# A change to a kernel

A Trainium2 kernel in raw Bass. Each change is traced through the code before it is run; then its result is given, and at the end why.

## The inputs

The reference program's inputs, by name, type and shape:

~~~text
L0_attn_x: float32 [1, 2048, 512]
L0_attn_ln1_g: float32 [512]
L0_attn_ln1_b: float32 [512]
L0_attn_ln2_g: float32 [512]
L0_attn_ln2_b: float32 [512]
L0_attn_tm_g: float32 [512]
L0_attn_tm_b: float32 [512]
L0_attn_time_decay: float32 [512]
L0_attn_time_first: float32 [512]
L0_attn_Wk: float32 [512, 512]
L0_attn_Wv: float32 [512, 512]
L0_attn_Wr: float32 [512, 512]
L0_attn_Wo: float32 [512, 512]
L0_attn_bo: float32 [512]
L0_attn_cm_g: float32 [512]
L0_attn_cm_b: float32 [512]
L0_attn_Wck: float32 [512, 2048]
L0_attn_Wcv: float32 [2048, 512]
L0_attn_Wcr: float32 [512, 512]
L0_ffn_gate_w: float32 [512, 32]
L0_ffn_e_bias: float32 [32]
L0_ffn_Wu: float32 [32, 512, 256]
L0_ffn_Wd: float32 [32, 256, 512]
L0_ffn_Wsu: float32 [512, 1024]
L0_ffn_Wsd: float32 [1024, 512]
~~~

## The kernel

This version passes the check below. Parts that the changes do not touch are left out, as marked.

~~~python
import concourse.bass as bass
from concourse import mybir
from contextlib import ExitStack
F = mybir.dt.float32
R = mybir.dt.float32r
HALF = mybir.dt.float16
I32 = mybir.dt.int32
U32 = mybir.dt.uint32
ALU = mybir.AluOpType
ACT = mybir.ActivationFunctionType
AX = mybir.AxisListType.X
P = 128
T, H = 2048, 512
NT = T // P
BT = 4
NB = NT // BT
BLK = BT * P
C = H // P
CI = 2048
NCI = CI // P
SI = 1024
NSI = SI // P
E, EI, TOPK, GROUPS = 32, 256, 4, 4
ROUTE_SCALE = 2.5
EPS_OUT, EPS_IN = 1e-5, 1e-12
SLOT_TILES = T * TOPK // P + E
GROUP = 8
# ... lines 28 to 30 left out
assert E == 1 << OWNER_BITS and GROUP == 1 << GROUP_BITS and SLOT_TILES % GROUP == 0
KB = 1024
SBUF0 = 16512
class Steps:
    def __init__(self, engine, sem, base=0):
        self.engine, self.sem, self.base, self.k = engine, sem, base, 0
# ... lines 37 to 40 left out
    def sync(self, apart=False):
        (wait_apart if apart else type(self.engine).wait_ge)(self.engine, self.sem, self.base + self.k)
def wait_apart(engine, sem, value):
    engine.wait_ge(sem, value)
    engine.nop(nofuse=True)
def program(nc, a, out, scratch):
    ctx = ExitStack()
    sem_names = {}
    def sem(name):
        if name not in sem_names:
            sem_names[name] = ctx.enter_context(nc.semaphore(name))
        return sem_names[name]
# ... lines 53 to 59 stand in the diff
        h_d = scratch("h_d", [T, H])
# ... lines 61 to 68 stand in the diff
        sbc = at("sbc", [P, H], F, 201.5)
        tf = at("tf", [P, C], F, 203.5)
        omtf = at("omtf", [P, C], F, 203.53125)
        ages = at("ages", [P, NT], F, 203.5625)
        mean0 = at("mean0", [P, NT], F, 203.625)
        rstd0 = at("rstd0", [P, NT], F, 203.6875)
        zrow = at("zrow", [P, H], HALF, 203.75)
        nsc = at("nsc", [P, 16, BT], F, 204.75)
        nsci = at("nsci", [P, 2, BT], I32, 205)
# ... lines 78 to 80 left out
        wck = [at(f"wck_{s}", [P, C, CI], R, 32 * n) for n, s in enumerate(("hi", "lo"))]
        wcr = [at(f"wcr_{s}", [P, C, H], R, 64 + 8 * n) for n, s in enumerate(("hi", "lo"))]
# ... lines 83 to 91 left out
        mixT = [at(f"mixT_{s}", [P, C, BLK], R, 140.25 + 8 * n) for n, s in enumerate(("hi", "lo"))]
        zo = at("zo", [P, 2, H], F, 156.25)
        wr = [at(f"wr_{s}", [P, C, H], R, 160.25 + 8 * n) for n, s in enumerate(("hi", "lo"))]
# ... lines 95 to 106 left out
        xcT = [at(f"xcT_{s}", [P, C, BLK + 1], R, 136 + 8.0625 * n) for n, s in enumerate(("hi", "lo"))]
        rc = at("rc", [P, BT, H], F, 152.5)
        ra = at("ra", [P, 2, BLK], F, 160.5)
        ksp = [at(f"ksp_{s}", [P, 2, BLK], R, 164.5 + 4 * n) for n, s in enumerate(("hi", "lo"))]
        hT = [at(f"hT_{c}", [P, 2, BLK], R, kb) for c, kb in enumerate((172.5, 176.5, 196, 186))]
        gw = [at(f"gw_{s}", [P, C, E], R, 180.5 + 0.5 * n) for n, s in enumerate(("hi", "lo"))]
        gwf = at("gwf", [P, C, E], F, 181.5)
        sgT = at("sgT", [E, BLK], F, 182)
        tmp = at("tmp", [P, BT, H], F, 186)
        scores = at("scores", [P, NT, E], F, 194)
        wsu = [at(f"wsu_{s}", [P, C, SI], R, 16 * n) for n, s in enumerate(("hi", "lo"))]
        wsd = [at(f"wsd_{s}", [P, NSI, H], R, 32 + 16 * n) for n, s in enumerate(("hi", "lo"))]
# ... lines 119 to 122 left out
        big = [at(f"big{n}", [P, NT, E], F, kb) for n, kb in enumerate((186, 188, 190, 192, 196, 198))]
        cmp4 = at("cmp4", [P, E, E], F, 186)
        hot_p = at("hot_p", [P, 2, NT, P], HALF, 172.5)
        hot_q = at("hot_q", [P, 2, NT, SLOT_TILES], HALF, 152.5)
        iota_p = at("iota_p", [P, P], F, 180.5)
        iota_q = at("iota_q", [P, SLOT_TILES], F, 181)
        token = at("token", [P, NT], F, 181.375)
        four = at("four", [P, NT], F, 181.4375)
        before = at("before", [P, GROUPS, GROUPS], F, 181.5)
        top8 = at("top8", [P, NT, 8], F, 181.5625)
        ebias = at("ebias", [P, E], F, 182.0625)
        small = at("small", [P, 8, NT * GROUPS], F, 182.1875)
        smi = at("smi", [P, 2, NT * GROUPS], I32, 184.1875)
        slot_i = at("slot_i", [P, TOPK, NT], I32, 184.6875)
        share = at("share", [P, TOPK, NT], F, 184.9375)
        ends_i = at("ends_i", [P, E], I32, 185.1875)
# ... lines 139 to 144 stand in the diff
        xT4 = at("xT4", [P, 2, C * P], F, 0)
        a4 = at("a4", [P, 2, EI], F, 8)
# ... lines 147 to 156 stand in the diff
        def rsqrt(dve, st, v, y):
            half, t = nsci[:, 0], nsc[:, 15]
            st.do(nc.vector.tensor_scalar(half, v.bitcast(I32), 1, None, ALU.logical_shift_right))
            st.sync()
            st.do(nc.vector.tensor_scalar(nsci[:, 1], half, -1.0, float(0x5F3759DF), ALU.mult, ALU.add))
            st.sync()
            st.do(nc.vector.tensor_copy(y, nsci[:, 1].bitcast(F)))
            for _ in range(3):
# ... lines 165 to 169 left out
                st.do(nc.vector.scalar_tensor_tensor(out=y, in0=t, scalar=1.5, in1=y, op0=ALU.add, op1=ALU.mult))
# ... lines 171 to 175 left out
        def stats(dve, st, src, eps):
# ... lines 177 to 182 left out
            st.do(nc.vector.tensor_scalar(nsc[:, 1], bna[:, :, 1], eps, None, ALU.add))
            st.sync()
        def dve_norms_a(dve, b):
# ... lines 186 to 189 left out
            mean_b, rstd_b = mean0[:, bass.ds(b * BT, BT)], rstd0[:, bass.ds(b * BT, BT)]
# ... lines 191 to 196 left out
            st.do(nc.vector.tensor_scalar(nsc[:, 3], nsc[:, 3], EPS_IN, None, ALU.add))
# ... lines 198 to 201 left out
            assert st.k == NORM_A, (st.k, NORM_A)
        def dve_norms_b(dve, b):
            st = Steps(dve, sem("s1_dve"), b * S1 + NORM_A)
            for j in range(BT):
                i = nc.vector.scalar_tensor_tensor(out=x1[:, j], in0=xb[:, j], scalar=bna[:, j, 0:1],
                                                   in1=g1b[:, 0], op0=ALU.subtract, op1=ALU.mult)
                i.then_inc(sem("x_free"), 1) if j == BT - 1 else st.do(i)
            dve.wait_ge(sem("x_free"), b + 2)
            for j in range(BT):
                st.do(nc.vector.scalar_tensor_tensor(out=x1[:, j], in0=x1[:, j], scalar=nsc[:, 4, j:j + 1],
                                                     in1=g1b[:, 1], op0=ALU.mult, op1=ALU.add))
# ... lines 213 to 215 left out
            for j in range(BT):
                st.do(nc.vector.scalar_tensor_tensor(out=x1[:, j], in0=x1[:, j], scalar=bna[:, j, 0:1],
                                                     in1=g1b[:, 2], op0=ALU.subtract, op1=ALU.mult))
            st.sync()
            dve.wait_ge(sem("m_done"), b + 1)
            for j in range(BT):
                nc.vector.scalar_tensor_tensor(out=xln[:, j], in0=x1[:, j], scalar=nsc[:, 2, j:j + 1],
                                               in1=g1b[:, 3], op0=ALU.mult, op1=ALU.add).then_inc(sem("xln_in"), 1)
            dve.wait_ge(sem("xln_in"), b * BT + BT)
            assert st.k == NORM_B, (st.k, NORM_B)
        def dve_mix(dve, b):
            for c in range(C):
                dve.wait_ge(sem("xt_in"), b * C + c + 3)
                nc.vector.scalar_tensor_tensor(out=mx[:, c], in0=xlnT[:, c, 0:BLK], scalar=omtf[:, c:c + 1],
                                               in1=mx[:, c], op0=ALU.mult, op1=ALU.add).then_inc(sem("mix_in"), 1)
# ... lines 231 to 233 left out
        def stage1_vector(dve):
# ... lines 235 to 238 left out
            nc.vector.tensor_scalar(omtf[:], tf[:], -1.0, 1.0, ALU.mult, ALU.add).then_inc(sem("omtf"), 1)
# ... lines 240 to 261 left out
            nc.vector.tensor_tensor(sbc[:], bank[5][:], bob[:], ALU.add).then_inc(sem("sbc_in"), 1)
# ... lines 263 to 275 left out
        def act_decay(act, b):
            wait_apart(act, sem("m_done"), b + 1)
            for j in range(BT):
                nc.scalar.activation(dec[:, j], tdb[:], ACT.Exp,
                                     scale=ages[:, bass.ds(b * BT + j, 1)]).then_inc(sem("dec_in"), 1)
# ... lines 281 to 284 left out
        def act_block1(act, b, last=False):
# ... lines 286 to 310 left out
        def stage1_gpsimd(pool):
            nc.gpsimd.memset(ident[:], 0.0).then_inc(sem("cst"), 1)
            nc.gpsimd.memset(onesq[:], 1.0).then_inc(sem("cst"), 1)
            nc.gpsimd.memset(zrow[:], 0.0).then_inc(sem("cst"), 1)
            pool.wait_ge(sem("cst"), 3)
            nc.gpsimd.affine_select(out=ident[:], in_=ident[:], compare_op=ALU.not_equal, fill=1.0, base=0,
                                    pattern=[[-1, P]], channel_multiplier=1).then_inc(sem("cst"), 1)
            nc.gpsimd.affine_select(out=tri[:], in_=onesq[:], compare_op=ALU.is_gt, fill=0.0, base=0,
                                    pattern=[[1, P]], channel_multiplier=-1).then_inc(sem("cst"), 1)
            nc.gpsimd.iota(ages[:], [[-P, NT]], base=T - 1, channel_multiplier=-1,
                           allow_small_or_imprecise_dtypes=True).then_inc(sem("ages_in"), 1)
            pool.sem_inc(sem("mixlo_in"), 4)
            pool.wait_ge(sem("whi"), 1)
            nc.gpsimd.tensor_tensor(wr[1][:].rearrange("p c n -> p (c n)"), raw[:],
                                    wr[0][:].rearrange("p c n -> p (c n)"), ALU.subtract).then_inc(sem("wlo"), 1)
            with pool.Fori(0, NB) as b:
                wait_apart(pool, sem("whi"), 2 * b + 2)
                nc.gpsimd.tensor_tensor(wck[1][:, bass.ds(b, 1)].rearrange("p a n -> p (a n)"), raw[:],
                                        wck[0][:, bass.ds(b, 1)].rearrange("p a n -> p (a n)"),
                                        ALU.subtract).then_inc(sem("wlo"), 1)
                for c in range(C):
                    pool.wait_ge(sem("mixhi_in"), b * C + c + 1)
                    nc.gpsimd.tensor_tensor(mixT[1][:, c], mx[:, c], mixT[0][:, c],
                                            ALU.subtract).then_inc(sem("mixlo_in"), 1)
                pool.wait_ge(sem("whi"), 2 * b + 3)
                nc.gpsimd.tensor_tensor(stage[:, :, 1], raw[:].rearrange("p (c n) -> p c n", c=C),
                                        stage[:, :, 0], ALU.subtract).then_inc(sem("wlo"), 1)
            pool.wait_ge(sem("whi"), 2 * NB + 2)
            nc.gpsimd.tensor_tensor(wcr[1][:].rearrange("p c n -> p (c n)"), raw[:],
                                    wcr[0][:].rearrange("p c n -> p (c n)"), ALU.subtract).then_inc(sem("wlo"), 1)
        def pe_block1(pe, b, last=False):
# ... lines 342 to 354 left out
            i.then_inc(sem("m_fin" if last else "m_done"), 1)
# ... lines 356 to 415 left out
        def sync_tokens(sp, b):
            wait_apart(sp, sem("x_free"), b + 1)
            sp.dma_start(xb[:], x_rows[bass.ds(b, 1)].rearrange("a p j d -> p (a j) d")).then_inc(sem("x_in"), 16)
        def sync_block1(sp, b, tokens=False, last=False):
            wait_apart(sp, sem("wlo"), 2 * b + 2)
            sp.dma_start(raw[:].rearrange("p (c n) -> p c n", c=C),
                         wcv_rows[bass.ds(b, 1)].rearrange("a p c n -> p (a c) n")).then_inc(sem("raw_in"), 16)
# ... lines 423 to 427 left out
            else:
                sp.dma_start(raw[:], wck_rows[bass.ds(b + 1, 1)].rearrange("a p n -> p (a n)")).then_inc(sem("raw_in"), 16)
# ... lines 430 to 433 left out
            for j in range(BT):
                wait_apart(sp, sem("z_free"), b * BT + j + 3)
                sp.dma_start(z_d[bass.ds((b * BT + j) * P, P)], zo[:, j % 2]).then_inc(sem(f"zo_st{j % 2}"), 16)
# ... lines 437 to 495 left out
        def dve_lo_xc(dve, b):
            for c in range(C):
                dve.wait_ge(sem("hiT_in"), b * C + c + 1)
                nc.vector.tensor_tensor(xcT[1][:, c, 1:BLK + 1], bank[6 + c % 2][:], xcT[0][:, c, 1:BLK + 1],
                                        ALU.subtract).then_inc(sem("loT_in"), 1)
        def dve_tail_a(dve, b):
            dve.wait_ge(sem("vc_done"), 2 + NCI * (b + 1))
# ... lines 503 to 505 left out
        def dve_tail_b(dve, b):
            st = Steps(dve, sem("tail_dve"), b * TAIL)
            dve.wait_ge(sem("u_in"), 4 + b * BT + BT)
            for j in range(BT):
                nc.vector.tensor_tensor(xx(b, j), xx(b, j), hb[:, j], ALU.add).then_inc(sem("xp_in"), 1)
# ... lines 511 to 513 left out
            for j in range(BT):
                nc.vector.tensor_scalar(hb[:, j], xx(b, j), bna[:, j, 0:1], nsc[:, 2, j:j + 1],
                                        ALU.subtract, ALU.mult).then_inc(sem("h_in"), 1)
            dve.wait_ge(sem("h_in"), b * BT + BT)
            assert st.k == TAIL, (st.k, TAIL)
        def dve_lo_h(dve, b):
            for c in range(C):
                dve.wait_ge(sem("hiTH_in"), b * C + c + 1)
                nc.vector.tensor_tensor(hT[c][:, 1], bank[6 + c % 2][:], hT[c][:, 0],
                                        ALU.subtract).then_inc(sem("loTH_in"), 1)
        def stage2_vector(dve, front):
# ... lines 525 to 530 left out
            nc.vector.tensor_tensor(gw[1][:], gwf[:], gw[0][:], ALU.subtract).then_inc(sem("gwlo"), 1)
# ... lines 532 to 551 left out
        def act_hi_xc(act, b, first=False):
# ... lines 553 to 567 left out
        def act_inner(act, n, i):
            act.wait_ge(sem("kc_in"), n + 1)
# ... lines 570 to 576 left out
        def act_router(act, b, i):
            if i == TH_AT:
                act_hi_h(act, b)
            if i == TH_AT + 1:
                act.wait_ge(sem("lg_in"), b + 1)
                nc.scalar.activation(sgT[:], bank[5][0:E], ACT.Sigmoid).then_inc(sem("sg_in"), 1)
# ... lines 583 to 591 left out
        def act_block2(act, b, first=False, last=False):
# ... lines 593 to 608 left out
        def pool_inner(pool, n, i):
            pool.wait_ge(sem("khi_in"), n + 1)
            nc.gpsimd.tensor_tensor(ksp[1][:, i % 2], ra[:, i % 2], ksp[0][:, i % 2],
                                    ALU.subtract).then_inc(sem("klo_in"), 1)
# ... lines 613 to 616 left out
        def pe_inner_up(pe, n, i, weights, rhs):
            pe.wait_ge(sem("kc_free"), n + 1)
            split_product(bank[4 + i % 2][:], lambda s, c: weights[s][:, c, i * P:(i + 1) * P],
                          rhs, C).then_inc(sem("kc_in"), 1)
# ... lines 621 to 662 left out
        def pe_scores(pe, b):
            wait_apart(pe, sem("sg_in"), b + 1)
            for j in range(BT):
                m = nc.tensor.transpose(bank[6][:, j * E:(j + 1) * E], sgT[:, j * P:(j + 1) * P], ident[0:E, 0:E])
            m.then_inc(sem("tsc_in"), 1)
        def pe_block2(pe, b, first=False):
# ... lines 669 to 682 left out
            def down(i):
# ... lines 684 to 686 left out
                pe_inner_down(pe, b * NCI + i, i, NCI - 1, lambda s: vring[:, i % 4, s * H:(s + 1) * H])
            def up(i):
                pe_inner_up(pe, b * NCI + i, i, wck, lambda s, c: xcT[s][:, c, 0:BLK])
            for i in range(NCI):
                pe_inner(pe, b - 1, i, b * NCI + i, up, down, not first, b * BT + BT)
            down(NCI - 2)
            down(NCI - 1)
        def stage2_tensor(pe):
            pe.wait_ge(sem("wlo"), 2 * NB + 2)
            pe_block2(pe, 0, first=True)
            pe.wait_ge(sem("gwlo"), 1)
            with pe.Fori(1, NB) as b:
                pe_block2(pe, b)
        hT_rows = hT_d.rearrange("b p s c t -> b c p s t")
        def sp_tail2(sp, b):
            wait_apart(sp, sem("xp_in"), b * BT + BT)
            sp.dma_start(xp_rows[bass.ds(b, 1)].rearrange("a p j d -> p (a j) d"),
                         f1[:, bass.ds(b & 1, 1)].rearrange("p a j d -> p (a j) d")).then_inc(sem("xp_st"), 16)
            wait_apart(sp, sem("h_in"), b * BT + BT)
            sp.dma_start(h_rows[bass.ds(b, 1)].rearrange("a p j d -> p (a j) d"), hb[:]).then_inc(sem("h_st"), 16)
        def sp_hT(sp, b):
            for c in range(C):
                wait_apart(sp, sem("loTH_in"), 8 + b * C + c + 1)
                sp.dma_start(hT_rows[bass.ds(b, 1), c].rearrange("a p s t -> p (a s) t"),
                             hT[c][:].bitcast(F)).then_inc(sem("ht_st"), 16)
        def sp_block2(sp, b, first=False, last=False):
            def ring(i):
                n = b * NCI + i
# ... lines 715 to 722 stand in the diff
            for i in range(4):
                ring(i)
            if not first:
                sp_tail2(sp, b - 1)
                if not last:
                    wait_apart(sp, sem("xp_st"), 16 * b)
                    sp.dma_start(f1[:, bass.ds((b + 1) & 1, 1)].rearrange("p a j d -> p (a j) d"),
                                 x_rows[bass.ds(b + 1, 1)].rearrange("a p j d -> p (a j) d")).then_inc(sem("x2_in"), 16)
            ring(4)
            if not first:
                sp_hT(sp, b - 1)
            for i in range(5, NCI):
                ring(i)
        def stage2_sync(sp):
# ... lines 737 to 743 stand in the diff
            sp.wait_ge(sem("zo_st0"), 32 * NB + 16)
            sp.wait_ge(sem("zo_st1"), 32 * NB + 16)
            sp.wait_ge(sem("sbc_in"), 1)
            sp.wait_ge(sem("wst"), 16 * NB + 16)
            sp_block2(sp, 0, first=True)
            with sp.Fori(1, NB - 1) as b:
                sp_block2(sp, b)
            sp_block2(sp, NB - 1, last=True)
        N3 = NB * NCI
        BETWEEN_AT = 2
        def pe_block3(pe, b, router=False, between=None):
# ... lines 755 to 763 left out
            rhs = lambda s, c: hTb[:, bass.ds(b & 1, 1), s, c].rearrange("p a t -> p (a t)")
# ... lines 765 to 773 left out
        def pe_counts(pe):
            pe.wait_ge(sem("sel_in"), 1)
            sel = big[3][:].rearrange("p n e -> p (n e)")
            nc.tensor.matmul(bank[6][:], tri[:], sel, start=True, stop=True)
            nc.tensor.matmul(bank[7][:], onesq[:], sel, start=True, stop=True).then_inc(sem("cnt_in"), 1)
# ... lines 779 to 785 stand in the diff
        def stage3_tensor(pe):
            pe_block3(pe, 0, router=True)
            pe_block3(pe, 1, between=pe_counts)
            pe_block3(pe, 2, between=lambda pe: pe_ids(pe, (0, 1)))
            pe_block3(pe, 3, between=lambda pe: pe_ids(pe, (2, 3)))
# ... lines 791 to 795 left out
        def act_hi3(act, *parts):
            for which, k in parts:
                act.wait_ge(sem(f"raw3_in{k % 2}"), 32 * (k // 2) + 32)
                act.wait_ge(sem("kc_in"), N3)
                dst, src = part3(0, which, k)
                nc.scalar.activation(dst, src, ACT.Copy).then_inc(sem("w3hi"), 1)
        def lo3(engine, ops, *parts):
            for which, k in parts:
                engine.wait_ge(sem("w3hi"), ORDER3.index((which, k)) + 1)
                hi, src = part3(0, which, k)
                ops.tensor_tensor(part3(1, which, k)[0], src, hi, ALU.subtract).then_inc(sem(f"ws{which}_lo{k // 2}"), 1)
        def act_block3(act, b, router=False):
# ... lines 808 to 816 left out
            act.wait_ge(sem("bs_st"), 16 * b + 16)
            for j in range(BT):
                nc.scalar.activation(so[:, j], bank[j][:], ACT.Copy).then_inc(sem("sh_in"), 1)
        def stage3_scalar(act):
            act_hi3(act, *ORDER3[:4])
            act_block3(act, 0, router=True)
            with act.Fori(1, NB) as b:
                act_block3(act, b)
        def pool_numbers(pool):
            pool.wait_ge(sem("sc_in"), NB)
            nc.gpsimd.iota(iota_p[:], [[1, P]], base=0, channel_multiplier=0, allow_small_or_imprecise_dtypes=True)
# ... lines 828 to 833 stand in the diff
                                    pattern=[[1, GROUPS], [-1, GROUPS]], channel_multiplier=0).then_inc(sem("num_in"), 1)
        def pool_block3(pool, b, first=False, last=False):
            for i in range(NSI):
                pool_inner(pool, N3 + b * NSI + i, i)
                if first and i < 4:
                    lo3(pool, nc.gpsimd, ORDER3[4 + i])
                if first and i == TH_AT + 2:
                    pool_numbers(pool)
            if last:
                first_gathers(pool)
            wait_apart(pool, sem("xps_in"), 16 * b + 16)
            for j in range(BT):
                pool.wait_ge(sem("sh_in"), b * BT + j + 1)
                nc.gpsimd.tensor_tensor(so[:, j], so[:, j], xps[:, j], ALU.add).then_inc(sem("bs_in"), 1)
        def stage3_gpsimd(pool):
            pool_block3(pool, 0, first=True)
            with pool.Fori(1, NB - 1) as b:
                pool_block3(pool, b)
            pool_block3(pool, NB - 1, last=True)
# ... lines 853 to 864 left out
        def load(sp, e, s):
            sp.dma_start(wu4[:, s].rearrange("p (c n) -> p c n", c=C),
                         wu_rows[bass.ds(e, 1)].rearrange("a p c i -> p (a c) i")).then_inc(sem(f"w4_in{s}"), 16)
            sp.dma_start(wd4[:, s].rearrange("p (c n) -> p c n", n=H),
                         wd_rows[bass.ds(e, 1)].rearrange("a p c i -> p (a c) i")).then_inc(sem(f"w4_in{s}"), 16)
# ... lines 870 to 878 left out
        def stage3_sync(sp):
# ... lines 880 to 896 left out
            for b in range(NB):
                if b + 2 < NB:
                    sp.wait_ge(sem("kc_in"), N3 + (b + 1) * NSI)
# ... lines 900 to 906 left out
                sp.dma_start(base_rows[b], so[:]).then_inc(sem("bs_st"), 16)
# ... lines 908 to 911 left out
        def routing_vector(dve):
            st = Steps(dve, sem("route"))
            v = nc.vector
            def run(instruction):
                st.do(instruction)
                st.sync()
# ... lines 918 to 948 left out
            tt(g8, g8, small[:, 1].unsqueeze(2).to_broadcast([P, NT * GROUPS, 8]), ALU.mult)
# ... lines 950 to 952 left out
            fourth = per_tile(top8[:, :, TOPK - 1])
            tt(wa, sfc, fourth, ALU.is_gt)
            tt(wb, sfc, fourth, ALU.is_equal)
            flat = lambda m: m.rearrange("p n e -> p (n e)")
            ones_row = onesq[:, 0:1].to_broadcast([P, NT * E])
            run(v.tensor_tensor_scan(flat(wc), ones_row, flat(wb), 0.0, ALU.mult, ALU.add))
            room = small[:, 2, 0:NT]
            st.do(v.memset(small[:, 3, 0:1], 0.0))
            run(v.tensor_copy(small[:, 3, 1:NT], wc[:, 0:NT - 1, E - 1]))
            run(v.tensor_reduce(room, wa, AX, ALU.add))
            tt(room, small[:, 3, 0:NT], room, ALU.subtract)
            run(v.tensor_scalar(room, room, float(TOPK), None, ALU.add))
            tt(wc, wc, per_tile(room), ALU.is_le)
            tt(wb, wb, wc, ALU.mult)
            st.do(v.tensor_tensor(sel, wa, wb, ALU.add))
            st.sync()
            v.tensor_scalar(small[:, 4, 0:1], small[:, 3, 0:1], 1.0, None, ALU.mult).then_inc(sem("sel_in"), 1)
            tt(wa, sc, sel, ALU.mult)
            den = small[:, 5, 0:NT]
            run(v.tensor_reduce(den, wa, AX, ALU.add))
            run(v.tensor_scalar(den, den, 1e-20, None, ALU.add))
            run(v.reciprocal(den, den))
            tt(wa, wa, per_tile(den), ALU.mult)
            run(v.tensor_scalar(wa, wa, ROUTE_SCALE, None, ALU.mult))
            run(v.tensor_tensor_scan(flat(wb), ones_row, flat(sel), 0.0, ALU.mult, ALU.add))
            tt(wb, wb, per_tile(four[:]), ALU.subtract)
            tt(wb, wb, sel, ALU.mult)
            dve.wait_ge(sem("cnt_in"), 1)
            run(v.tensor_copy(flat(wd), bank[7][:]))
            st.do(v.memset(wc[:, 0], 0.0))
            st.sync()
            for n in range(1, NT):
                tt(wc[:, n], wc[:, n - 1], wd[:, n - 1], ALU.add)
            cnt = small[:, 6, 0:E]
            tiles_of = small[:, 6, E:2 * E]
            tt(cnt, wc[:, NT - 1], wd[:, NT - 1], ALU.add)
            run(v.tensor_scalar(cnt, cnt, float(P - 1), None, ALU.add))
            run(v.tensor_copy(smi[:, 0, 0:E], cnt))
            run(v.tensor_scalar(smi[:, 1, 0:E], smi[:, 0, 0:E], 7, None, ALU.arith_shift_right))
            run(v.tensor_copy(tiles_of, smi[:, 1, 0:E]))
            run(v.tensor_scalar(tiles_of, tiles_of, 1.0, None, ALU.max))
            ends, first = small[:, 7, 0:E], small[:, 7, E:2 * E]
            run(v.tensor_tensor_scan(ends, onesq[:, 0:E], tiles_of, 0.0, ALU.mult, ALU.add))
            tt(first, ends, tiles_of, ALU.subtract)
            run(v.tensor_scalar(first, first, float(P), None, ALU.mult))
            run(v.tensor_copy(ends_i[:], ends))
            tt(flat(wc), flat(wc), bank[6][:], ALU.add)
            tt(wc, wc, first.unsqueeze(1).to_broadcast([P, NT, E]), ALU.add)
            slot_f = small[:, 0]
            for k in range(TOPK):
                st.do(v.scalar_tensor_tensor(out=wd, in0=wb, scalar=float(k + 1), in1=wc, op0=ALU.is_equal, op1=ALU.mult))
                run(v.scalar_tensor_tensor(out=sfc, in0=wb, scalar=float(k + 1), in1=wa, op0=ALU.is_equal, op1=ALU.mult))
                st.do(v.tensor_reduce(slot_f[:, k * NT:(k + 1) * NT], wd, AX, ALU.add))
                run(v.tensor_reduce(share[:, k], sfc, AX, ALU.add))
            slot_flat = slot_i[:].rearrange("p k n -> p (k n)")
            run(v.tensor_copy(slot_flat, slot_f))
            st.do(v.tensor_scalar(smi[:, 0], slot_flat, 7, None, ALU.arith_shift_right))
            run(v.tensor_scalar(smi[:, 1], slot_flat, P - 1, None, ALU.bitwise_and))
            q, r = small[:, 1], small[:, 2]
            st.do(v.tensor_copy(q, smi[:, 0]))
            run(v.tensor_copy(r, smi[:, 1]))
            for k in range(TOPK):
                if k >= 2:
                    dve.wait_ge(sem("ids_mm"), k - 1)
                col = lambda m: m[:, k * NT:(k + 1) * NT]
# ... lines 1018 to 1026 stand in the diff
                run(v.tensor_tensor(cmp4[:], ends.unsqueeze(1).to_broadcast(sh),
                                    iota_q[:, m * E:(m + 1) * E].unsqueeze(2).to_broadcast(sh), ALU.is_le))
                run(v.tensor_reduce(small[:, 3 + m // 2, (m % 2) * E:(m % 2) * E + E], cmp4[:], AX, ALU.add))
            owner = small[:, 3:5].rearrange("p a b -> p (a b)")[:, 0:SLOT_TILES]
            run(v.tensor_scalar(owner, owner, float(E - 1), None, ALU.min))
            packed = small[:, 6:8].rearrange("p a b -> p (a b)")[:, 0:SLOT_TILES]
            run(v.tensor_copy(packed, owner))
            for k in range(1, PACK):
                run(v.scalar_tensor_tensor(out=packed[:, 0:SLOT_TILES - k], in0=owner[:, k:], scalar=float(1 << OWNER_BITS * k),
                                           in1=packed[:, 0:SLOT_TILES - k], op0=ALU.mult, op1=ALU.add))
            run(v.tensor_scalar(passes_i[:, 1:2], ends_i[:, E - 1:E], 1, None, ALU.subtract))
            run(v.tensor_scalar(passes_i[:, 0:1], passes_i[:, 1:2], GROUP_BITS, None, ALU.arith_shift_right))
# ... lines 1039 to 1044 stand in the diff
        PASSES = SLOT_TILES // GROUP
        def owners(engine, g, n=GROUP):
            for k in range(n):
                if k % PACK == 0:
                    word = engine.value_load(owner_i[0:1, bass.ds(g + k, 1)], min_val=0,
                                             max_val=(1 << OWNER_BITS * PACK) - 1)
                yield k, (word >> OWNER_BITS * (k % PACK)) & E - 1
        def first_owners(engine, n):
            return [e for _, e in owners(engine, 0, n)]
        def slot_of(ring, e):
            return ring[:, bass.ds(e & 3, 1)].rearrange("p a n -> p (a n)")
        def stage4_tensor(pe):
            def tin(g, u):
# ... lines 1058 to 1061 left out
                m.then_inc(sem("t4"), 1)
            def up(g, u, e):
# ... lines 1064 to 1066 left out
                for c in range(C):
                    m = nc.tensor.matmul(bank[2 + u][:, 0:EI], xT4[:, u, c * P:(c + 1) * P],
                                         slot_of(wu4[:, :, c * EI:(c + 1) * EI], e), start=c == 0, stop=c == C - 1)
                m.then_inc(sem("u4"), 1)
            def turn(g, u):
                pe.wait_ge(sem("s4"), g + 1)
                pe.wait_ge(sem("al4"), g + 1)
                for c in range(EI // P):
                    m = nc.tensor.transpose(bank[4 + u][:, c * P:(c + 1) * P], a4[:, u, c * P:(c + 1) * P], ident[:])
                m.then_inc(sem("at4"), 1)
# ... lines 1077 to 1083 stand in the diff
            def step(g, u, e):
                up(g, u, e)
                tin(g + 1, 1 - u)
                down(g - 1, 1 - u)
                turn(g, u)
            pe.wait_ge(sem("sh_in"), NB * BT)
            pe.wait_ge(sem("owner_in"), 1)
            passes = passes_of(pe)
            tin(0, 0)
            up(0, 0, first_owners(pe, 1)[0])
            tin(1, 1)
            turn(0, 0)
            with pe.Fori(0, PASSES - 1) as i, pe.If(i < passes):
                for k, e in owners(pe, GROUP * i + 1):
                    step(GROUP * i + 1 + k, (1 + k) % 2, e)
            rest = GROUP * passes
            last = rest + GROUP - 1
            for k, e in owners(pe, rest + 1, GROUP - 1):
                if k < GROUP - 2:
                    step(rest + 1 + k, (1 + k) % 2, e)
            up(last, 1, e)
            down(last - 1, 0)
            turn(last, 1)
            down(last, 1)
        def stage4_scalar(act):
            def x_in(g, u):
                act.wait_ge(sem("t4"), g + 1)
                act.wait_ge(sem("u4"), g + 1)
                nc.scalar.activation(xT4[:, u], bank[u][:], ACT.Copy).then_inc(sem("xt4"), 1)
            def relu(g, u):
                act.wait_ge(sem("u4"), g + 3)
                act.wait_ge(sem("at4"), g + 1)
                nc.scalar.activation(a4[:, u], bank[2 + u][:, 0:EI], ACT.Relu).then_inc(sem("r4"), 1)
            def a_hi(g, u):
                act.wait_ge(sem("at4"), g + 3)
                act.wait_ge(sem("d4"), g + 1)
                nc.scalar.activation(aT4[:, u, 0], bank[4 + u][:, 0:EI], ACT.Copy).then_inc(sem("ah4"), 1)
            def w_hi(g, u, e):
# ... lines 1122 to 1148 stand in the diff
            rest = GROUP * passes
            last = rest + GROUP - 1
# ... lines 1151 to 1159 stand in the diff
                nc.vector.tensor_tensor(a4[:, u], a4[:, u], a4[:, u], ALU.mult).then_inc(sem("s4"), 1)
            def a_lo(g, u):
                dve.wait_ge(sem("ah4"), g + 1)
                nc.vector.tensor_tensor(aT4[:, u, 1], bank[4 + u][:, 0:EI], aT4[:, u, 0],
# ... lines 1164 to 1191 stand in the diff
            nc.gpsimd.tensor_copy(idc[:, u:u + 1], ids[:, bass.ds(g, 1)]).then_inc(sem("idc_in"), 1)
            wait_apart(pool, sem("idc_in"), g + 1)
            pool.indirect_dma_start(out=xg[:, u], out_offset=None, in_=h_d,
                                    in_offset=bass.IndirectOffsetOnAxis(ap=idc[:, u:u + 1].bitcast(U32), axis=0)
                                    ).then_inc(sem(f"xg_in{u}"), 16)
        def first_gathers(pool):
            pool.wait_ge(sem("ids_in"), 1)
            pool.wait_ge(sem("h_st"), 16 * NB + 16)
# ... lines 1200 to 1227 stand in the diff
                    end = sp.value_load(ends_i[0:1, bass.ds(4 * r + s - 4, 1)], min_val=1, max_val=SLOT_TILES)
                    wait_apart(sp, sem("d4"), end + 2)
# ... lines 1230 to 1279 stand in the diff
            stage2_sync(sp)
            stage3_sync(sp)
            stage4_sync(sp)
            stage5_sync(sp)
        @block.gpsimd
        def _(pool):
            stage1_gpsimd(pool)
# ... lines 1287 to 1299 stand in the diff
            stage2_vector(dve, front)
            routing_vector(dve)
            stage4_vector(dve)
            stage5_vector(dve)
# ... lines 1304 to 1309 left out
def kernel(**inputs):
# ... lines 1311 to 1320 left out
    out = nc.dram_tensor("out", (1, T, H), _mybir.dt.float32, kind="ExternalOutput").ap()
# ... lines 1322 to 1324 left out
~~~

## The check

Each version is built for the chip and then run in the instruction-level simulator with its race detector on. The run must end, and the outputs must be finite and agree with the reference within bounds. A version can fail by a data race, a semaphore race, a deadlock, NaN or inf, wrong values, a read of memory that it has not written, or a refusal by the build. The simulator fills memory that was never written with NaN and refuses most reads of bytes that still belong to an earlier tile. The race detector takes semaphore waits and drains, with what follows from them, as order. Queue order serves between TensorE's matmuls and transposes, except in the row-tile case below; on another engine it does not order a compute instruction's write after an earlier compute instruction's read, whatever the distance. It also counts as data races, when nothing orders them, two engines on one PSUM bank and 32-partition quadrant, reads included; two matmuls from different row tiles of one tiling mode into one bank and quadrant; and two Pool instructions in which different Q7 cores both read or both write the same 16 partitions, the cores being counted from each operand's start partition. A wait on an engine's compute instruction covers its earlier compute instructions. Most reads of SBUF or PSUM bytes last written under another tensor's name are refused, padding included.

## Change 1, to the kernel above

~~~diff
--- before.py
+++ after.py
@@ -53,7 +53,6 @@
     def at(name, shape, dt, kb):
         return nc.alloc_sbuf_tensor_at(name, shape, dt, offset=SBUF0 + int(kb * KB))
     with ctx:
-        assert SLOT_TILES - E == NB * NCI
         z_d = scratch("z_d", [T, H])
         wcv_d = scratch("wcv_d", [NCI, P, 2 * H])
         xp_d = scratch("xp_d", [T, H])
@@ -61,8 +60,8 @@
         hT_d = scratch("hT_d", [NB, P, 2, C, BLK])
         z_rows, xp_rows, h_rows = (m.rearrange("(b j p) d -> b p j d", j=BT, p=P) for m in (z_d, xp_d, h_d))
         base_d = scratch("base_d", [T, H])
-        y_d = scratch("y_d", [SLOT_TILES * P, H])
-        y_spare = y_d.rearrange("(m p) d -> m p d", p=P)[E:]
+        y_d = scratch("y_d", [T * TOPK + 2 * P, H])
+        y_rows = y_d[0:T * TOPK].rearrange("(n p k) d -> n p (k d)", p=P, k=TOPK)
         base_rows = base_d.rearrange("(b j p) d -> b p j d", j=BT, p=P)
         ident = at("ident", [P, P], F, 200.5)
         onesq = at("onesq", [P, P], F, 201)
@@ -139,6 +138,9 @@
         owner_i = at("owner_i", [P, SLOT_TILES], I32, 185.3125)
         passes_i = at("passes_i", [P, 2], I32, 185.6875)
         ids = at("ids", [P, SLOT_TILES], I32, 206.0)
+        rows_i = at("rows_i", [P, SLOT_TILES], I32, 206.5)
+        spare = at("spare", [P, SLOT_TILES], F, 207)
+        hot_f = [at(f"hot_f{k}", [P, NT, SLOT_TILES], HALF, kb) for k, kb in enumerate((100.5, 96))]
         wu4 = at("wu4", [P, 4, C * EI], F, 120)
         wd4 = at("wd4", [P, 4, EI // P * H], F, 136)
         xg = at("xg", [P, 2, H], F, 96)
@@ -147,10 +149,10 @@
         aT4 = at("aT4", [P, 2, 2, EI], R, 10)
         yo = at("yo", [P, 2, H], F, 14)
         wds = at("wds", [P, 2, 2, EI // P * H], R, 34)
-        idc = at("idc", [P, 2], I32, 100)
-        yg = at("yg", [P, 2, TOPK, H], F, 52)
-        acc = at("acc", [P, 2, H], F, 68)
-        idc5 = at("idc5", [P, 2, TOPK], I32, 100.0625)
+        idc = at("idc", [P, 2], I32, 100.0)
+        idy = at("idy", [P, 2], I32, 100.125)
+        yg = at("yg", [P, 4, TOPK * H], F, 104)
+        acc = at("acc", [P, NT, H], F, 64)
         bank = [ctx.enter_context(nc.psum_tensor(f"bank{i}", [P, 512], F)) for i in range(8)]
         block = ctx.enter_context(nc.Block())
         RSQRT_STEPS = 3 + 9
@@ -715,8 +717,6 @@
                 if not (first and i < 4):
                     wait_apart(sp, sem("vc_done"), n - 1)
                 sp.dma_start(vring[:, i % 4].bitcast(F), wcv_d[i]).then_inc(sem(f"vr_in{i % 4}"), 16)
-                sp.dma_start(y_spare[bass.ds(n, 1)].rearrange("a p (s n) -> (a p) s n", s=2),
-                             zrow[:].bitcast(F).unsqueeze(1).to_broadcast([P, 2, H // 2])).then_inc(sem("y_fill"), 16)
             if not last:
                 wait_apart(sp, sem("trT_in"), b * C + C)
                 sp.dma_start(f2[:], z_rows[bass.ds(b + 1, 1)].rearrange("a p j d -> p (a j) d")).then_inc(sem("zl_in"), 16)
@@ -737,7 +737,7 @@
             for name, credit in (("u_in", 4), ("h_st", 16), ("kc_free", 2), ("klo_in", 2), ("vc_done", 2),
                                  ("loTH_in", 8), ("ht_st", 16),
                                  ("bs_st", 16), ("xt4", 2), ("u4", 2), ("r4", 2), ("at4", 2), ("al4", 2),
-                                 ("d4", 2), ("y4", 2), ("y_st0", 16), ("y_st1", 16)):
+                                 ("d4", 2), ("y4", 2)):
                 sp.sem_inc(sem(name), credit)
             sp.wait_ge(sem("wlo"), 2 * NB + 2)
             sp.dma_start(gwf[:], square("L0_ffn_gate_w")).then_inc(sem("gwf_in"), 16)
@@ -779,7 +779,11 @@
         def pe_ids(pe, choices):
             for k in choices:
                 pe.wait_ge(sem("hot_in"), k + 1)
+                if k == 0:
+                    nc.tensor.matmul(bank[7][:], zrow[:, 0:P], zrow[:], start=True, stop=False)
                 for n in range(NT):
+                    nc.tensor.matmul(bank[7][:, k * SLOT_TILES:(k + 1) * SLOT_TILES], hot_p[:, k % 2, n],
+                                     hot_f[k % 2][:, n], start=False, stop=k == TOPK - 1 and n == NT - 1)
                     m = nc.tensor.matmul(bank[6][:, 0:SLOT_TILES], hot_p[:, k % 2, n], hot_q[:, k % 2, n],
                                          start=k == 0 and n == 0, stop=k == TOPK - 1 and n == NT - 1)
                 m.then_inc(sem("ids_mm"), 1)
@@ -828,6 +832,8 @@
             nc.gpsimd.iota(iota_q[:], [[1, SLOT_TILES]], base=0, channel_multiplier=0, allow_small_or_imprecise_dtypes=True)
             nc.gpsimd.iota(token[:], [[P, NT]], base=0, channel_multiplier=1, allow_small_or_imprecise_dtypes=True)
             nc.gpsimd.iota(four[:], [[TOPK, NT]], base=0, channel_multiplier=0, allow_small_or_imprecise_dtypes=True)
+            nc.gpsimd.iota(spare[:], [[0, SLOT_TILES // 2], [P, 2]], base=T * TOPK + 1, channel_multiplier=1,
+                           allow_small_or_imprecise_dtypes=True)
             nc.gpsimd.memset(before[:], 1.0).then_inc(sem("num_in"), 1)
             pool.wait_ge(sem("num_in"), 1)
             nc.gpsimd.affine_select(out=before[:], in_=before[:], compare_op=ALU.is_gt, fill=0.0, base=0,
@@ -1018,9 +1024,9 @@
                 st.do(v.tensor_tensor(hot_p[:, k % 2], iota_p[:].unsqueeze(1).to_broadcast([P, NT, P]),
                                       col(r).unsqueeze(2).to_broadcast([P, NT, P]), ALU.is_equal))
                 shape_q = [P, NT, SLOT_TILES]
-                run(v.tensor_tensor(hot_q[:, k % 2], iota_q[:].unsqueeze(1).to_broadcast(shape_q),
+                run(v.tensor_tensor(hot_f[k % 2][:], iota_q[:].unsqueeze(1).to_broadcast(shape_q),
                                     col(q).unsqueeze(2).to_broadcast(shape_q), ALU.is_equal))
-                v.tensor_tensor(hot_q[:, k % 2], hot_q[:, k % 2], token[:].unsqueeze(2).to_broadcast(shape_q),
+                v.tensor_tensor(hot_q[:, k % 2], hot_f[k % 2][:], token[:].unsqueeze(2).to_broadcast(shape_q),
                                 ALU.mult).then_inc(sem("hot_in"), 1)
             for m in range(SLOT_TILES // E):
                 sh = [P, E, E]
@@ -1039,6 +1045,16 @@
             v.tensor_copy(owner_i[:], packed).then_inc(sem("owner_in"), 1)
             dve.wait_ge(sem("ids_mm"), TOPK)
             v.tensor_copy(ids[:], bank[6][:, 0:SLOT_TILES]).then_inc(sem("ids_in"), 1)
+            choice, other_row = small[:, 0:2].rearrange("p a b -> p (a b)")[:, 0:SLOT_TILES], small[:, 2:4].rearrange("p a b -> p (a b)")[:, 0:SLOT_TILES]
+            run(v.tensor_copy(choice, bank[7][:, 0:SLOT_TILES]))
+            for k in range(1, TOPK):
+                run(v.scalar_tensor_tensor(out=choice, in0=bank[7][:, k * SLOT_TILES:(k + 1) * SLOT_TILES],
+                                           scalar=float(k + 1), in1=choice, op0=ALU.mult, op1=ALU.add))
+            run(v.scalar_tensor_tensor(out=other_row, in0=choice, scalar=0.0, in1=spare[:], op0=ALU.is_equal, op1=ALU.mult))
+            run(v.scalar_tensor_tensor(out=choice, in0=bank[6][:, 0:SLOT_TILES], scalar=float(TOPK), in1=choice,
+                                       op0=ALU.mult, op1=ALU.add))
+            run(v.scalar_tensor_tensor(out=choice, in0=choice, scalar=-1.0, in1=other_row, op0=ALU.add, op1=ALU.add))
+            v.tensor_copy(rows_i[:], choice).then_inc(sem("rows_in"), 1)
         N4 = N3 + NB * NSI
         def passes_of(engine):
             return engine.value_load(passes_i[0:1, 0:1], min_val=E // GROUP - 1, max_val=PASSES - 1)
@@ -1077,7 +1093,6 @@
             def down(g, u):
                 pe.wait_ge(sem("al4"), g + 3)
                 pe.wait_ge(sem("wl4"), g + 1)
-                pe.wait_ge(sem("wlb4"), g + 1)
                 pe.wait_ge(sem("y4"), g + 1)
                 split_product(bank[6 + u][:], lambda s, c: aT4[:, u, s, c * P:(c + 1) * P],
                               lambda s, c: wds[:, u, s, c * H:(c + 1) * H], EI // P).then_inc(sem("d4"), 1)
@@ -1122,27 +1137,21 @@
                 act.wait_ge(sem("d4"), g + 1)
                 wait_apart(act, sem("win"), e + 1)
                 nc.scalar.activation(wds[:, u, 0], slot_of(wd4, e), ACT.Copy).then_inc(sem("wh4"), 1)
-            def store(g, u):
-                wait_apart(act, sem("y4"), g + 3)
-                act.dma_start(y_d[bass.ds(g * P, P)], yo[:, u]).then_inc(sem(f"y_st{u}"), 16)
-            def step(g, u, e, stores=True, more=True):
+            def step(g, u, e, more=True):
                 a_hi(g - 1, 1 - u)
                 w_hi(g, u, e)
                 relu(g, u)
                 if more:
                     x_in(g + 1, 1 - u)
-                if stores:
-                    store(g - 2, u)
             act.wait_ge(sem("vc_done"), 2 + N4)
             act.wait_ge(sem("owner_in"), 1)
             passes = passes_of(act)
-            act.wait_ge(sem("y_fill"), 16 * NB * NCI)
             e0, e1 = first_owners(act, 2)
             w_hi(0, 0, e0)
             x_in(0, 0)
             relu(0, 0)
             x_in(1, 1)
-            step(1, 1, e1, stores=False)
+            step(1, 1, e1)
             with act.Fori(0, PASSES - 1) as i, act.If(i < passes):
                 for k, e in owners(act, GROUP * i + 2):
                     step(GROUP * i + 2 + k, k % 2, e)
@@ -1151,9 +1160,6 @@
             for k, e in owners(act, rest + 2, GROUP - 2):
                 step(rest + 2 + k, k % 2, e, more=k < GROUP - 3)
             a_hi(last, 1)
-            store(last - 1, 0)
-            store(last, 1)
-        HALF_W = EI // P * H // 2
         def stage4_vector(dve):
             def square4(g, u):
                 dve.wait_ge(sem("r4"), g + 3)
@@ -1164,28 +1170,31 @@
                                         ALU.subtract).then_inc(sem("al4"), 1)
             def w_lo(g, u, e):
                 dve.wait_ge(sem("wh4"), g + 1)
-                nc.vector.tensor_tensor(wds[:, u, 1, 0:HALF_W], slot_of(wd4[:, :, 0:HALF_W], e),
-                                        wds[:, u, 0, 0:HALF_W], ALU.subtract).then_inc(sem("wl4"), 1)
-            def take_y(g, u):
+                nc.vector.tensor_tensor(wds[:, u, 1], slot_of(wd4, e), wds[:, u, 0], ALU.subtract).then_inc(sem("wl4"), 1)
+            def take_y(g, u, first=False):
                 dve.wait_ge(sem("d4"), g + 3)
-                dve.wait_ge(sem(f"y_st{u}"), (g - u) * 8 + 16)
+                if not first:
+                    dve.wait_ge(sem(f"y_st{u}"), (g - u) * 8)
                 nc.vector.tensor_copy(yo[:, u], bank[6 + u][:]).then_inc(sem("y4"), 1)
-            def step(g, u, e):
+            def step(g, u, e, first=False):
                 a_lo(g - 1, 1 - u)
                 w_lo(g, u, e)
                 square4(g, u)
-                take_y(g - 1, 1 - u)
+                take_y(g - 1, 1 - u, first)
             dve.wait_ge(sem("owner_in"), 1)
             passes = passes_of(dve)
-            w_lo(0, 0, first_owners(dve, 1)[0])
+            e0, e1, e2 = first_owners(dve, 3)
+            w_lo(0, 0, e0)
             square4(0, 0)
+            step(1, 1, e1, first=True)
+            step(2, 0, e2, first=True)
             with dve.Fori(0, PASSES - 1) as i, dve.If(i < passes):
-                for k, e in owners(dve, GROUP * i + 1):
-                    step(GROUP * i + 1 + k, (1 + k) % 2, e)
+                for k, e in owners(dve, GROUP * i + 3):
+                    step(GROUP * i + 3 + k, (1 + k) % 2, e)
             rest = GROUP * passes
             last = rest + GROUP - 1
-            for k, e in owners(dve, rest + 1, GROUP - 1):
-                step(rest + 1 + k, (1 + k) % 2, e)
+            for k, e in owners(dve, rest + 3, GROUP - 3):
+                step(rest + 3 + k, (1 + k) % 2, e)
             a_lo(last, 1)
             take_y(last, 1)
         def gather(pool, g, u):
@@ -1200,28 +1209,33 @@
             gather(pool, 0, 0)
             gather(pool, 1, 1)
         def stage4_gpsimd(pool):
-            def w_lo(g, u, e):
-                wait_apart(pool, sem("wh4"), g + 1)
-                nc.gpsimd.tensor_tensor(wds[:, u, 1, HALF_W:], slot_of(wd4[:, :, HALF_W:], e),
-                                        wds[:, u, 0, HALF_W:], ALU.subtract).then_inc(sem("wlb4"), 1)
-            def step(g, u, e):
-                wait_apart(pool, sem("t4"), g + 1)
-                gather(pool, g + 2, u)
-                w_lo(g, u, e)
+            def scatter(g, u):
+                nc.gpsimd.tensor_copy(idy[:, u:u + 1], rows_i[:, bass.ds(g, 1)]).then_inc(sem("idy_in"), 1)
+                wait_apart(pool, sem("idy_in"), g + 1)
+                wait_apart(pool, sem("y4"), g + 3)
+                pool.indirect_dma_start(out=y_d, out_offset=bass.IndirectOffsetOnAxis(ap=idy[:, u:u + 1].bitcast(U32), axis=0),
+                                        in_=yo[:, u], in_offset=None).then_inc(sem(f"y_st{u}"), 16)
+            def fetch(g, u):
+                wait_apart(pool, sem("t4"), g - 1)
+                gather(pool, g, u)
             pool.wait_ge(sem("owner_in"), 1)
+            pool.wait_ge(sem("rows_in"), 1)
             passes = passes_of(pool)
+            fetch(2, 0)
+            fetch(3, 1)
             with pool.Fori(0, PASSES - 1) as i, pool.If(i < passes):
-                for k, e in owners(pool, GROUP * i):
-                    step(GROUP * i + k, k % 2, e)
+                for k in range(GROUP):
+                    scatter(GROUP * i + k, k % 2)
+                    fetch(GROUP * i + k + 4, k % 2)
             rest = GROUP * passes
-            for k, e in owners(pool, rest):
-                if k < GROUP - 2:
-                    step(rest + k, k % 2, e)
-                else:
-                    w_lo(rest + k, k % 2, e)
+            for k in range(GROUP):
+                scatter(rest + k, k % 2)
+                if k < GROUP - 4:
+                    fetch(rest + k + 4, k % 2)
         def stage4_sync(sp):
             for s in range(3):
                 landed(sp, 0, s)
+            base_load(sp)
             sp.wait_ge(sem("owner_in"), 1)
             with sp.Fori(1, E // 4) as r:
                 for s in range(4):
@@ -1230,50 +1244,43 @@
                     load(sp, 4 * r + s, s)
                     landed(sp, r if s else r - 1, (s - 1) % 4)
             landed(sp, E // 4 - 1, 3)
-        def stage5_gpsimd(pool):
-            passes = passes_of(pool)
+        YRING = 4
+        def base_load(sp):
+            sp.wait_ge(sem("bs_st"), 16 * NB + 16)
+            sp.wait_ge(sem("kc_in"), N4)
+            for b in range(NB):
+                sp.dma_start(acc[:, b * BT:(b + 1) * BT], base_rows[b]).then_inc(sem("acc_in"), 16)
+        def stage5_sync(sp):
+            sp.wait_ge(sem("owner_in"), 1)
+            passes = passes_of(sp)
             for u in range(2):
-                wait_apart(pool, sem(f"y_st{u}"), 8 * GROUP * passes + 8 * GROUP + 16)
+                wait_apart(sp, sem(f"y_st{u}"), 8 * GROUP * passes + 8 * GROUP)
             def fetch(n, u):
-                nc.gpsimd.tensor_copy(idc5[:, u], slot_i[:, :, bass.ds(n, 1)].rearrange("p k a -> p (k a)")).then_inc(sem("idc5_in"), 1)
-                wait_apart(pool, sem("idc5_in"), n + 1)
-                for k in range(TOPK):
-                    pool.indirect_dma_start(out=yg[:, u, k], out_offset=None, in_=y_d,
-                                            in_offset=bass.IndirectOffsetOnAxis(ap=idc5[:, u, k:k + 1].bitcast(U32), axis=0)
-                                            ).then_inc(sem(f"yg_in{u}{k}"), 16)
-            fetch(0, 0)
-            fetch(1, 1)
-            with pool.Fori(1, NT // 2) as i:
-                for n, u in ((2 * i, 0), (2 * i + 1, 1)):
-                    wait_apart(pool, sem("o5"), TOPK * (n - 1))
-                    fetch(n, u)
+                sp.dma_start(yg[:, u], y_rows[bass.ds(n, 1)].rearrange("a p m -> (a p) m")).then_inc(sem(f"yg_in{u}"), 16)
+            for u in range(YRING):
+                fetch(u, u)
+            with sp.Fori(1, NT // YRING) as i:
+                for u in range(YRING):
+                    wait_apart(sp, sem("o5"), TOPK * (YRING * i + u - YRING + 1))
+                    fetch(YRING * i + u, u)
         def stage5_vector(dve):
-            with dve.Fori(0, NT // 2) as i:
-                for n, u in ((2 * i, 0), (2 * i + 1, 1)):
-                    wait_apart(dve, sem(f"acc_in{u}"), 16 * i + 16)
+            dve.wait_ge(sem("acc_in"), 16 * NB)
+            with dve.Fori(0, NT // YRING) as i:
+                for u in range(YRING):
+                    n = YRING * i + u
+                    wait_apart(dve, sem(f"yg_in{u}"), 16 * i + 16)
+                    row = acc[:, bass.ds(n, 1)].rearrange("p a d -> p (a d)")
                     for k in range(TOPK):
-                        wait_apart(dve, sem(f"yg_in{u}{k}"), 16 * i + 16)
-                        nc.vector.scalar_tensor_tensor(out=acc[:, u], in0=yg[:, u, k],
-                                                       scalar=share[:, k, bass.ds(n, 1)], in1=acc[:, u],
+                        nc.vector.scalar_tensor_tensor(out=row, in0=yg[:, u, k * H:(k + 1) * H],
+                                                       scalar=share[:, k, bass.ds(n, 1)], in1=row,
                                                        op0=ALU.mult, op1=ALU.add).then_inc(sem("o5"), 1)
                         wait_apart(dve, sem("o5"), TOPK * n + k + 1)
-        def stage5_sync(sp):
-            sp.wait_ge(sem("bs_st"), 16 * NB + 16)
-            for u in range(2):
-                sp.dma_start(acc[:, u], base_d[u * P:(u + 1) * P]).then_inc(sem(f"acc_in{u}"), 16)
-            def emit(n, u, i, more=True):
-                wait_apart(sp, sem("o5"), TOPK * (n + 1))
-                sp.dma_start(out[0, bass.ds(n * P, P)], acc[:, u]).then_inc(sem(f"o_st{u}"), 16)
-                if more:
-                    wait_apart(sp, sem(f"o_st{u}"), 16 * i + 16)
-                    sp.dma_start(acc[:, u], base_d[bass.ds((n + 2) * P, P)]).then_inc(sem(f"acc_in{u}"), 16)
-            with sp.Fori(0, NT // 2 - 1) as i:
-                emit(2 * i, 0, i)
-                emit(2 * i + 1, 1, i)
-            emit(NT - 2, 0, NT // 2 - 1, more=False)
-            emit(NT - 1, 1, NT // 2 - 1, more=False)
-            for u in range(2):
-                sp.wait_ge(sem(f"o_st{u}"), 16 * (NT // 2))
+        def stage5_scalar(act):
+            with act.Fori(0, NT) as n:
+                wait_apart(act, sem("o5"), TOPK * n + TOPK)
+                act.dma_start(out[0, bass.ds(n * P, P)],
+                              acc[:, bass.ds(n, 1)].rearrange("p a d -> p (a d)")).then_inc(sem("o_st"), 16)
+            act.wait_ge(sem("o_st"), 16 * NT)
         @block.sync
         def _(sp):
             stage1_sync(sp)
@@ -1287,13 +1294,13 @@
             stage2_gpsimd(pool)
             stage3_gpsimd(pool)
             stage4_gpsimd(pool)
-            stage5_gpsimd(pool)
         @block.scalar
         def _(act):
             stage1_scalar(act)
             stage2_scalar(act)
             stage3_scalar(act)
             stage4_scalar(act)
+            stage5_scalar(act)
         @block.vector
         def _(dve):
             front = stage1_vector(dve)
~~~

### Trace

1. The diff, hunk by hunk.
- The assert, `y_spare` and `y_fill` go. `y_d` becomes 8448 rows and `y_rows` views it by token.
- New SBUF names: `rows_i` 206.5, `spare` 207, `hot_f0` 100.5, `hot_f1` 96, `idy` 100.125, `yg` 104, `acc` 64.
- The credits of `y_st0` and `y_st1` are removed.
- `pe_ids` gains a zeroing matmul and per-choice matmuls into `bank[7]`.
- An iota fills `spare`.
- The routing writes `hot_f` and derives `rows_i` from banks 6 and 7 (`rows_in`).
- `wlb4` goes, and VectorE computes all of `wds[:, u, 1]`.
- The ScalarE store becomes a GpSimd scatter (`idy_in`, `y4`, `y_st`).
- `base_load` fills `acc`. Stage 5 moves to SP loads and ScalarE stores.

2. Does the SBUF top fit? `spare` is 96 × 4 = 384 bytes at 16512 + 207 × 1024 = 228480 and ends at 228864. The Trainium skill, page "SBUF — State Buffer", gives 224 KiB = 229376 bytes per partition, so 512 bytes remain. `rows_i` spans 206.5 to 206.875, clear of `ids` (206 to 206.375).

3. Layout of the middle region, in KiB.
- `hot_f` is 16 × 96 × 2 = 3072 bytes: `hot_f0` is [100.5, 103.5) and `hot_f1` is [96, 99).
- `xg` is [96, 100), `idc` 100.0, `idy` 100.125.
- `yg` is 4 × 2048 × 4 bytes = [104, 136), overlapping `wu4` [120, 136).
- `acc` is 16 × 512 × 4 bytes = [64, 96).

4. `hot_f1` against `xg`. The last TensorE read of `hot_f1` is k = 3, which ends in `ids_mm` = 4. VectorE does `dve.wait_ge(sem("ids_mm"), TOPK)` and then increments `ids_in`. `first_gathers` starts with `pool.wait_ge(sem("ids_in"), 1)`, so the gathers into `xg` follow those reads. The declarations of `hTb`, `so`, `xps` and the stage-3 staging are left out (lines 119 to 122), so their overlap with `hot_f` and `acc` cannot be traced.

5. Does the zeroing matmul into `bank[7]` follow the read of the counts? VectorE runs `run(v.tensor_copy(flat(wd), bank[7][:]))`, synced, long before the first `hot_in` increment, and `pe.wait_ge(sem("hot_in"), 1)` precedes the matmul. `zrow` was set in stage 1 ahead of `cst`, and its operands are half precision on both sides. `start=True` clears the bank's bits, writes zeros and sets all 512 columns. The later `start=False` matmuls add into columns k × 96 to k × 96 + 95, at most column 383. Between blocks 2 and 3 the shared-expert code uses banks 0 to 5, so the sums survive.

6. Reuse of `hot_f[k % 2]`: for k = 2 VectorE waits `ids_mm` ≥ 1, for k = 3 ≥ 2. The `bank[7]` matmul of n = 15 is issued before the `m` that carries the increment, and a wait covers earlier instructions of that engine. The rewrite is ordered.

7. Row arithmetic. A filled slot has `choice` = k + 1 and row 4 × token + k, at most 8191. An empty slot has bank 6 = 0 and choice 0, so row = spare − 1 = 8192 + 128 × (g % 2) + p, at most 8447, inside 8448 rows. Indices are unique within one scatter. Each new VectorE instruction has one PSUM input. `other_row` covers `small[:, 2:4]`, whose last reader (`owner`) was synced through `run`. The new `spare` iota precedes the memset that raises `num_in`. VectorE's wait on `num_in` is left out, and its reads of `token` depend on the same one.

8. Two scatters into the same spare rows. Tiles g and g + 2 share parity. Scatter g + 2 waits `y4` ≥ g + 5, which is credit 2 plus `take_y(g + 2)`. That take waits `y_st{u}` ≥ (g + 2 − u) × 8. For g = 0 this is 16, the completion of scatter 0. For g = 4, u = 0 it is 48, three scatters (0, 2, 4). The DRAM writes and `yo` are ordered. Only one scatter per `y_st{u}` is in flight, so 16-multiples are unambiguous.

9. The index slot `idy[:, u]`. `scatter` begins with `nc.gpsimd.tensor_copy(idy[:, u:u + 1], rows_i[...])`, and only afterwards waits `idy_in` and `y4`. Scatter 0's DMA reads `idy[:, 0]` as its offset operand. Is scatter 2's copy ordered after that DMA? The GpSimd sequence runs as follows.
- scatter 0: DMA issued.
- fetch 4: `t4` ≥ 3, `idc_in` ≥ 5.
- scatter 1: `idy_in` ≥ 2, `y4` ≥ 4.
- fetch 5: `t4` ≥ 4, `idc_in` ≥ 6.
- scatter 2: copy into `idy[:, 0]`.

`y4` ≥ 4 is `take_y(1, 1, first=True)`, which has no `y_st` wait, and neither does `take_y(0)`. `t4` ≥ 4 is `tin(3)`, issued in TensorE's `step(2)` before `down(1)`. The only `y4` wait behind it is `down(0)` with `y4` ≥ 1, met by credit. None of these follows from `y_st0` ≥ 16. The first wait that does is `y4` ≥ 5, and it stands after the copy.

10. Could another DMA completion supply the order? `tin(3)` follows from gather 3 on `xg_in1`, issued before scatter 0. For a middle trip, copy g + 2 follows `take_y(g + 1)`, which waits `y_st{1-u}` only up to scatter g − 1, and `tin(g + 3)`, whose gather predates scatter g. The Trainium skill, page "DMA: Bandwidth & Descriptors", states that the completion semaphore is the ordering an author has, and a shared queue is no substitute. The check likewise does not let queue order place a compute instruction's write after an earlier compute instruction's read on GpSimd. By contrast `idc[:, u]` in `fetch(g)` waits `t4` ≥ g − 1, meaning `tin(g − 2)`, which consumed gather g − 2. `idy` has no such chain. The write in scatter 2 and the read by scatter 0's DMA are unordered on every schedule. The loop bound has `min_val` 3, so tile 2 is always reached.

11. Is there a deadlock before that? Scatter 0 needs `take_y(0)`, hence `d4` ≥ 3 and `down(0)`, after `tin(2)`, which needs gather 2, issued earlier. `take_y(2)` needs scatter 0 only. Scatter 1 needs `down(1)` after `tin(3)`, with gather 3 already issued. The chain advances. `base_load` waits `bs_st` and `kc_in`, which stage 3 supplies without stage 4.

12. Stage 5. With last = 8 × passes + 7, each parity has 4 × passes + 4 scatters, giving 64 × passes + 64, which equals the wait. `yg` over `wu4` is written after the last scatter, which follows the last `up`. Refill of slot u for n waits `o5` ≥ 4 × (n − 3), the end of tile n − 4. `acc_in` and `o_st` are waited only at their totals, 64 and 256. These counts agree.

13. Weighing. Space, PSUM accumulation, row indices and stage-5 counts close. The overlaps of `hot_f` and `acc` with stage-3 tensors depend on lines left out and carry no verdict. The printed lines show one certain fault: the copy into `idy[:, 0]` for tile 2 is not ordered after scatter 0's DMA read of it. The forecast is a data race early in stage 4.

Verdict before the run: it fails with a data race (chance of passing: 17 in 100).

### Result

The version failed with a data race.

~~~text
RaceCondition: Single-core race (core 0)
WRITE(idy_155) without proper synchronization with prior op READ(idy_155) that updates y_st0 to 16, but this WRITE only waited on y_st0 >= 0.
Prior Instruction I-1270 :  PL DMACopy out=[dt.float32@y_d_set:[[512, 8448], [1, 512]]] in=[dt.float32@yo_152_set:[[1024, 128], [1, 512]], dt.uint32@idy_155_set:[[2, 128], [1, 1]], R[Pool_last_index_1268]] queue=qPoolDynamic mode=Copy oob_is_err=True cce_op=AluOpType.bypass single_packet=False ant_dge_precooked=False  update:S[y_st0]+=16
Current Instruction I-1315 :  PL TensorCopy out=[dt.int32@idy_155_set:[[2, 128], [1, 1]]] in=[dt.int32@rows_i_142_set:R[Pool_tmp_1318][[96, 128], [1, 1]]]  update:S[idy_in]++1
~~~

## Trying a fix

Step 9 found this fault: `I-1270` is scatter 0, whose read of `idy_155` ends in `y_st0` at 16, and `I-1315` is scatter 2's copy, holding only `y_st0 >= 0`. The `y4` wait must precede the copy; `idc` already has its `t4` wait first.

~~~diff
--- before.py
+++ after.py
@@ -1211,7 +1211,7 @@
         def stage4_gpsimd(pool):
             def scatter(g, u):
+                wait_apart(pool, sem("y4"), g + 3)
                 nc.gpsimd.tensor_copy(idy[:, u:u + 1], rows_i[:, bass.ds(g, 1)]).then_inc(sem("idy_in"), 1)
                 wait_apart(pool, sem("idy_in"), g + 1)
-                wait_apart(pool, sem("y4"), g + 3)
                 pool.indirect_dma_start(out=y_d, out_offset=bass.IndirectOffsetOnAxis(ap=idy[:, u:u + 1].bitcast(U32), axis=0),
                                         in_=yo[:, u], in_offset=None).then_inc(sem(f"y_st{u}"), 16)
~~~

The copy for tile g now follows `take_y(g)`, which from g = 2 on has waited for scatter g - 2 on `y_st{u}`. The DMA still follows both waits. No count changes, and nothing but `scatter` waits on `idy_in`, so no deadlock arises. Later parts of stage 4 and stage 5 were not reached by the failing run; the overlaps of `acc` with left-out tensors remain the main risk, a modest one. Chance of passing: 82 in 100.

The patched version passed the check.

The pass confirms the `y4` wait as sufficient order for the copy into `idy`; the patched version was not run on a chip. The patch cures the fault and keeps the whole change. "The `y4` wait must precede the copy" is too strong: a wait on `y_st{u}` ≥ (g - u) × 8 before the copy would order it too. The overlaps of `acc` were a guess at left-out lines.

## Why change 1 failed

The deciding rule comes from the check, which takes semaphore waits and drains as order: on GpSimd, queue order does not place a compute instruction's write after an earlier DMA's read; a semaphore wait or a drain must, or what follows from one. Before the change the ScalarE store had no index slot, and the refills of `idc5` in stage 5 waited on `o5`, which VectorE raised only after the `yg_in` waits on the DMAs that had read the slot.

On a chip (not run) harm is unsettled: the Trainium skill, page "DMA: Bandwidth & Descriptors", names the completion semaphore as the ordering an author has, and nothing printed settles when an indirect DMA finishes reading its index operand.

The trace in hindsight. Steps 9 and 10 decided it, with the right pair and the missing `y_st0` ≥ 16.

Three slips do not touch the finding. Step 1 lists `yg` and `acc` among the new names, though both existed and were moved and resized. Step 7 says that each new VectorE instruction has one PSUM input, where at most one is right: the one that writes `other_row`, for example, has none. Step 11 says that `take_y(2)` needs scatter 0 only; that is the only scatter it needs, but its wait `d4` ≥ 5 also needs `down(2)`, which TensorE issues after `tin(4)`. Gather 4 is issued before scatter 1, so the chain still advances.

Steps 4, 5 (banks 0 to 5), 7 (`num_in`) and 9 to 11 (the waits inside `tin`) rested in part on left-out lines. The patched version differs from the failing one in `scatter` alone and passes, so none of these points raises a report in the simulator.

To carry over. When a change adds an indirect DMA fed from an index buffer whose slots are reused, check that the copy refilling a slot stands after an explicit drain on GpSimd or a wait that follows from the completion semaphore of the DMA that last read that slot. A wait placed between the copy and the new DMA comes too late for that copy.
